# A change to a kernel

A Trainium2 kernel in raw Bass for eight cores. Each change is traced through the code before it is run; then its result is given, and at the end why.

## The inputs

From the reference program:

~~~python
kernel_name = 'mk_sandwich_d1_jaxref_1024_b5df21'
~~~

The reference program's inputs, by name, type and shape, before any split over the cores:

~~~text
L0_attn_x: float32 [4, 4096, 1024]
L0_attn_w_qkv: float32 [3072, 1024]
L0_attn_b_qkv: float32 [3072]
L0_attn_w_out: float32 [1024, 1024]
L0_attn_b_out: float32 [1024]
L0_attn_omega: float32 [2, 16, 64, 32]
L0_attn_quad_nodes: float32 [2]
L0_attn_quad_weights: float32 [2]
L0_ffn_rail_maker: float32 [4, 64, 16, 16]
L0_ffn_rail_up_proj: float32 [4, 64, 64, 16]
L0_ffn_w_cproj: float32 [1024, 16384]
~~~

## The kernel

This version passes the check below. Parts that the changes do not touch are left out, as marked.

~~~python
import numpy as np
from collections import Counter
from contextlib import ExitStack
import concourse.bass as bass
import concourse.mybir as mybir
from concourse.bass_utils import run_bass_kernel_spmd
F32 = mybir.dt.float32
BF16 = mybir.dt.bfloat16
AF = mybir.ActivationFunctionType
ALU = mybir.AluOpType
AP = bass.AP
B, T, DM = 4, 4096, 1024
NOWN = 2048
DB = 8
EPS = 1e-5
E20 = float(np.exp(np.float32(20.0)))
EM20 = float(np.exp(np.float32(-20.0)))
INV_SQRT32 = float(np.float32(1.0) / np.float32(np.sqrt(np.float32(32.0))))
NSCALE = float(2.0 ** 20)
LN_NS_HALF = float(10.0 * np.log(2.0))
NB, NC = 16, 8
NT = 16
NG = 16
STR = ([(g, tb) for tb in range(4) for g in range(2)]
       + [(g, tb) for g in range(2, NG - 2) for tb in range(4)]
       + [(g, tb) for tb in range(4) for g in range(NG - 2, NG)])
NSTR = len(STR)
LAST = NSTR - 1
NA = 6
SEMS = (
    "din", "deye", "dcst", "dcs2", "dwk0", "dwk1", "dwv0", "dwv1", "dwq", "dwo", "drt", "dbf", "dlo",
    "dxl0", "dxl1", "dxa0", "dxa1", "dao0", "dao1", "dai0", "dai1", "dxt0", "dxt1", "dx10", "dx11", "dl3",
    "dwc00", "dwc01", "dwc10", "dwc11", "dlt", "dxr0", "dxr1", "dxr2", "dxr3", "dout",
    "v_sv", "a_sv", "v_ini", "a_hi", "v_lo", "v_cst", "v_st1", "a_rs1", "v_lnx", "p_tx", "v_tx", "a_tx",
    "p_k", "a_zk", "a_sqk", "p_nk", "v_nk", "a_rnk", "p_mk", "v_znk", "a_fk", "v_fk",
    "p_tk", "v_tk", "p_q", "a_zq", "a_sqq", "p_nq", "v_nq", "a_rnq", "p_bq", "v_znq", "p_mq",
    "a_fq", "v_fq", "p_v", "a_v", "p_S", "a_S", "p_ks", "v_ks", "p_x", "v_A", "p_c", "v_ctx",
    "p_tc", "v_tc", "p_o", "a_o", "v_sh", "v_s2", "a_r2", "v_x1", "v_s3", "a_r3", "v_lt",
    "p_tl", "a_tl", "p_rb", "v_rb", "p_ra", "a_ge", "p_cp", "v_oa", "v_sf", "v_sm", "a_rf", "v_nmf",
    "a_ap", "v_fin",
)
HEADS = ((0, 6), (6, 12), (12, 16))
def p_order(b):
    if b < 0:
        return []
    if b == 0:
        return ([("TX", 0, 0), ("TX", 0, 1), ("K", 0, 0), ("K", 0, 1), ("TX", 1, 0), ("TX", 1, 1),
                 ("K", 1, 0), ("K", 1, 1), ("K", 0, 2), ("K", 0, 3), ("K", 1, 2), ("K", 1, 3)]
                + [("V", 0, 0), ("V", 0, 1), ("V", 1, 0), ("V", 1, 1), ("V", 0, 2), ("V", 0, 3)]
# ... lines 50 to 52 left out
    a, z = b - 1, b - 2
    own, inner, z_in = NC <= b < NB, a >= NC, z >= NC
    if b == NB - 1:
        return ([("K", b, 0), ("TK", a, 0), ("K", b, 1), ("TC", z, 1), ("TK", a, 1), ("K", b, 2),
# ... lines 57 to 109 left out
    if own:
        o += [("Q", b, 3)]
    if inner:
        o += [("C", a, 3), ("C", a, 4), ("O", a, 0), ("C", a, 5), ("O", a, 1)]
    return o
def f_order(b):
    a = b - 1
    own, inner = NC <= b < NB, a >= NC
    o = []
    if b == NB:
        return [("KS", a, 0)]
    if b == 0:
        return [u for h in range(2) for k in range(2)
                for u in (("NK", k, h), ("MK", k, 2 * h), ("MK", k, 2 * h + 1))]
    if b == 1:
        return [("KS", 0, 0)]
    if b == NC:
        return ([("NK", b, 0)] + [("MK", b, u) for u in range(4)] + [("KS", a, 0), ("NQ", b, 0),
                ("BQ", b, 0), ("BQ", b, 1), ("MQ", b, 0), ("MQ", b, 1)])
    if a > NC:
        o += [("BQ", a, 0), ("BQ", a, 1), ("MQ", a, 0), ("MQ", a, 1)]
    if inner:
        o += [("BQ", a, 2), ("BQ", a, 3), ("MQ", a, 2), ("MQ", a, 3)]
    if b < NC:
        o += [("NK", b, 0), ("MK", b, 0), ("MK", b, 1), ("NK", b, 1)]
    elif own:
        o += [("NK", b, 0), ("MK", b, 0), ("MK", b, 1)]
    if b < NB:
        o += [("MK", b, 2), ("MK", b, 3)]
    if b == NB - 1:
        return o + [("NQ", b, 0), ("KS", a, 0), ("BQ", b, 0), ("BQ", b, 1), ("MQ", b, 0), ("MQ", b, 1),
                    ("BQ", b, 2), ("BQ", b, 3), ("MQ", b, 2), ("KS", a, 1), ("MQ", b, 3)]
    if own or a >= 0 and b < NC or inner:
        o += [("KS", a, 0)]
    if inner and own:
        o += [("KS", a, 1)]
    if own:
        o += [("NQ", b, 0)]
    return o
P_USE = [u for b in range(-1, NB + 1) for u in p_order(b)]
F_USE = [u for b in range(NB + 1) for u in f_order(b)]
P_BANK = {u: i % 3 for i, u in enumerate(P_USE)}
F_BANK = {u: i % 2 for i, u in enumerate(F_USE)}
def v_count(b, j):
    if b < 2:
        return 4 * (j // 2) + 2 * b + j % 2 + 1
    return 4 * b + j + 1
def nk_count(b, h):
    return fk_count(b, h) if b < NC else NC + b + 1
def fk_count(b, h):
    return 2 * h + b + 1 if b < 2 else 2 * b + h + 1
def k_count(b, i):
    return 4 * (i // 2) + 2 * b + i % 2 + 1 if b < 2 else 4 * b + i + 1
def build_nc():
    nc = bass.Bass("TRN2", target_bir_lowering=False)
    def dram_in(name, shape):
        return nc.dram_tensor(name, list(shape), F32, kind="ExternalInput")
# ... lines 167 to 184 left out
    y_out = nc.dram_tensor("y_out", [NOWN, DM], F32, kind="ExternalOutput")
    x1_dr = nc.dram_tensor("x1_dr", [NOWN, DM], F32)
    ao_dr = nc.dram_tensor("ao_dr", [NOWN, DM], F32)
    ln3_dr = nc.dram_tensor("ln3_dr", [4 * 128, DM], BF16)
    es = ExitStack()
    with es:
        def sb(n, shp, dt):
            return es.enter_context(nc.sbuf_tensor(n, list(shp), dt))
# ... lines 193 to 202 left out
        onec = sb("onec", (128, 1), BF16)
# ... lines 204 to 228 left out
        rmt_bf = es_rmt.enter_context(nc.sbuf_tensor("rmt_bf", [16, 4096], BF16))
        es_rmt.close()
        xt = [sb("xt0", (128, DM), F32), sb("xt1", (128, DM), F32)]
        ai = [sb("ai0", (128, DM), F32), sb("ai1", (128, DM), F32)]
        lnt = [sb("lnt0", (128, DM), BF16), sb("lnt1", (128, DM), BF16)]
        S = {s: es.enter_context(nc.semaphore("sem_" + s)) for s in SEMS}
        with nc.psum_tensor("psS", [128, 512], F32) as psS, \
             nc.psum_tensor("psX", [128, 1024], F32) as psX, \
             nc.psum_tensor("psF0", [128, 512], F32) as psF0, \
             nc.psum_tensor("psF1", [128, 512], F32) as psF1, \
             nc.psum_tensor("psP0", [128, 512], F32) as psP0, \
             nc.psum_tensor("psP1", [128, 512], F32) as psP1, \
             nc.psum_tensor("psP2", [128, 512], F32) as psP2:
            psF, psP = [psF0, psF1], [psP0, psP1, psP2]
        with nc.psum_tensor("ps_below", [128, 5 * 512], F32), \
             nc.psum_tensor("psPt0", [128, 1024], BF16) as psPt0, \
             nc.psum_tensor("psPt1", [128, 1024], BF16) as psPt1, \
             nc.psum_tensor("psPt2", [128, 1024], BF16) as psPt2:
            psPt = [psPt0, psPt1, psPt2]
        psB = es.enter_context(nc.psum_tensor("psB", [128, 2048], F32))
        psZ = es.enter_context(nc.psum_tensor("psZ", [128, 2048], F32))
        es_attn = ExitStack()
        def sba(n, shp, dt):
            return es_attn.enter_context(nc.sbuf_tensor(n, list(shp), dt))
# ... lines 253 to 256 left out
        with nc.sbuf_tensor("qf_last", [128, 2048], BF16) as qf_last:
# ... lines 258 to 261 left out
        with nc.sbuf_tensor("ao2", [128, 512], F32) as ao2, \
             nc.sbuf_tensor("ao3", [128, 512], F32) as ao3:
# ... lines 264 to 268 left out
        kT = [sba("kT0", (128, 2048), BF16), sba("kT1", (128, 2048), BF16)]
# ... lines 270 to 274 left out
        def sbo(n, shp, dt):
            return es_own.enter_context(nc.sbuf_tensor(n, list(shp), dt))
# ... lines 277 to 289 left out
        def x_buf(b, tt):
            return xt[tt] if b == 1 else xl[tt]
        def q_feat(a):
            return qf if a < NB - 1 else qf_last
        def o_buf(a, j):
            return ao[j] if a == NB - 1 else ao[j % 2]
        es_own.close()
        with nc.sbuf_tensor("rut_bf", [16, 16384], BF16) as rut_bf:
            pass
        with nc.sbuf_tensor("bvo_f", [1, 2 * DM], F32) as bvo_f, \
             nc.sbuf_tensor("bvo_lo", [1, 2 * DM], BF16) as bvo_lo:
            pass
        es_attn.close()
        wc0 = sb("wc0", (128, 8 * 1024), BF16)
        l3 = [sb("l3_%d" % i, (128, 4 * 1024), BF16) for i in range(2)]
        wcb = [wc0, sb("wc1", (128, 8 * 1024), BF16)]
        l3 += [sb("l3_%d" % i, (128, 4 * 1024), BF16) for i in range(2, 4)]
        hb = [sb("h%d" % i, (128, 8 * 512), BF16) for i in range(3)]
        oacc = sb("oacc", (128, 16 * 1024), F32)
        x1t = [xt[0], ai[0], xt[1], ai[1]]
        def tensor_program(t):
            n = Counter()
            heldP, heldF = {}, {}
            def p_bank(use, freed, count):
                assert P_USE[n["P"]] == use
                n["P"] += 1
                k = P_BANK[use]
                if k in heldP:
                    t.wait_ge(S[heldP[k][0]], heldP[k][1])
                heldP[k] = (freed, count)
                return k
            def f_bank(use, freed, count):
                assert F_USE[n["F"]] == use
                n["F"] += 1
                k = F_BANK[use]
                if k in heldF:
                    t.wait_ge(S[heldF[k][0]], heldF[k][1])
                heldF[k] = (freed, count)
                return psF[k]
            def turn(bank, src):
                for db in range(DB):
                    m = t.transpose(psPt[bank][:, db * 128:(db + 1) * 128],
                                    src[:, db * 128:(db + 1) * 128], eye_bf[:, :])
                return m
            def tx(b, tt):
                freed = ("v_tx", 2 * b + tt + 1) if b <= NC + 1 else ("a_tx", 2 * (b - NC - 2) + tt + 1)
                k = p_bank(("TX", b, tt), *freed)
                t.wait_ge(S["v_lnx"], 2 * b + tt + 1)
                turn(k, lnx[tt]).then_inc(S["p_tx"], 1)
            def tk(a, c):
                k = p_bank(("TK", a, c), "v_tk", 2 * (a - NC) + c + 1)
                t.wait_ge(S["v_fk"], fk_count(a, 1))
                turn(k, kT[a % 2][:, c * 1024:c * 1024 + 1024]).then_inc(S["p_tk"], 1)
            def tc(a, c):
                k = p_bank(("TC", a, c), "v_tc", 2 * (a - NC) + c + 1)
                t.wait_ge(S["v_ctx"], 6 * (a - NC) + 3 * c + 3)
                turn(k, ctx[c]).then_inc(S["p_tc"], 1)
            def tl(k):
                bank = p_bank(("TL", 0, k), "a_tl", k + 1)
                t.wait_ge(S["v_lt"], k + 1)
                turn(bank, lnt[k % 2]).then_inc(S["p_tl"], 1)
            def proj(k, w, b, i, jj):
                for db in range(DB):
                    c = db * 1024 + (2 * i + jj) * 128
                    m = t.matmul(psP[k][:, jj * 256:(jj + 1) * 256], w[:, c:c + 128],
                                 AP(xT[b % 2], db * 128, [[2048, 128], [1024, 2], [1, 128]]),
                                 start=(db == 0), stop=(db == DB - 1))
                return m
# ... lines 358 to 372 left out
            def proj_q(b, i, jj):
                if jj == 0:
                    p_bank(("Q", b, i), "a_zq", 4 * (b - NC) + i + 1)
                    if b == NC and i == 0:
                        t.wait_ge(S["dwq"], 16)
                m = proj(P_BANK["Q", b, i], wq_bf, b, i, jj)
                if jj:
                    m.then_inc(S["p_q"], 1)
            def proj_v(b, j, part):
                oh, tt = j // 2, j % 2
                if part == 0:
                    p_bank(("V", b, j), "a_v", v_count(b, j))
                    if b == 0 and tt == 0:
                        t.wait_ge(S["dwv%d" % oh], 16)
                    if b == 0 and j == 0:
                        t.wait_ge(S["a_hi"], 1)
                        t.wait_ge(S["dlo"], 16)
                ps = psP[P_BANK["V", b, j]]
                for db in range(4 * part, 4 * part + 4):
                    t.matmul(ps[:, :], xT[b % 2][:, tt * 1024 + db * 128:tt * 1024 + db * 128 + 128],
                             wv_bf[:, db * 1024 + oh * 512:db * 1024 + oh * 512 + 512],
                             start=(db == 0), stop=False)
                if part:
                    t.matmul(ps[:, :], ones[:, :], biasrows[:, oh * 512:oh * 512 + 512],
                             start=False, stop=True).then_inc(S["p_v"], 1)
            def norm_k(b, h, halves):
                ps = f_bank(("NK", b, h), "v_nk", nk_count(b, h))
                t.wait_ge(S["a_sqk"], fk_count(b, halves[-1]))
                for hf in halves:
                    for tt in range(2):
                        for q in range(4):
                            sc, c = (4 * hf + q) * 256 + tt * 128, 16 * hf + 8 * tt + 2 * q
                            m = t.matmul(ps[:, c:c + 2], sq[:, sc:sc + 128], sel2_bf[:, :],
                                         start=True, stop=True)
                m.then_inc(S["p_nk"], 1)
            def om_k(b, u):
                h, tt = u // 2, u % 2
                ps = f_bank(("MK", b, u), "v_znk", k_count(b, u))
                t.wait_ge(S["a_zk"], k_count(b, 2 * h + 1))
                for q in range(4):
                    jb = 4 * h + q
                    m = t.matmul(ps[:, q * 128:(q + 1) * 128],
                                 zK[:, jb * 256 + tt * 128:jb * 256 + tt * 128 + 128],
                                 omega_bf[:, jb * 128:(jb + 1) * 128], start=True, stop=True)
                m.then_inc(S["p_mk"], 1)
            def norm_q(b):
                ps = f_bank(("NQ", b, 0), "v_nq", b - NC + 1)
                t.wait_ge(S["a_sqq"], 2 * (b - NC) + 2)
                for jb in range(8):
                    g = jb % 4
                    m = t.matmul(ps[32 * g:32 * g + 32, 0:256], selN_bf[:, jb * 32:jb * 32 + 32],
                                 sq[:, jb * 256:(jb + 1) * 256], start=(jb < 4), stop=(jb >= 4),
                                 tile_position=(0, 32 * g), skip_group_check=True)
                m.then_inc(S["p_nq"], 1)
            def spread(ps, rn, i):
                for jj in range(2):
                    jb = 2 * i + jj
                    m = t.matmul(ps[:, jj * 256:(jj + 1) * 256], selT_bf[:, jb * 128:(jb + 1) * 128],
                                 rn[:, :], start=True, stop=True)
                return m
            def spread_q(a, i):
                ps = f_bank(("BQ", a, i), "v_znq", 4 * (a - NC) + i + 1)
                t.wait_ge(S["a_rnq"], a - NC + 1)
                spread(ps, rnQ, i).then_inc(S["p_bq"], 1)
            def om(ps, zn, i):
                for jj in range(2):
                    jb = 2 * i + jj
                    c = (i % 2) * 512 + jj * 256
                    m = t.matmul(ps[:, jj * 256:(jj + 1) * 256], omega_bf[:, jb * 128:(jb + 1) * 128],
                                 zn[:, c:c + 256], start=True, stop=True)
                return m
            def om_q(a, i):
                ps = f_bank(("MQ", a, i), "a_fq", 4 * (a - NC) + i + 1)
                t.wait_ge(S["v_znq"], 4 * (a - NC) + i + 1)
                om(ps, znQ, i).then_inc(S["p_mq"], 1)
            def state(a, c):
                t.wait_ge(S["v_fk"], fk_count(a, 1))
                t.wait_ge(S["a_v"], v_count(a, 3))
                if a >= NC:
                    t.wait_ge(S["a_S"], 1 + 2 * (a - NC) + c)
                for p in range(8):
                    for hh in range(2):
                        kw = {} if hh == 0 else {"tile_position": (0, 64)}
                        kc = c * 1024 + p * 128 + hh * 64
                        vc = c * 1056 + (2 * p + hh) * 66
                        m = t.matmul(psS[hh * 64:hh * 64 + 64, p * 64:p * 64 + 64],
                                     kT[a % 2][:, kc:kc + 64], va[a % 2][:, vc:vc + 64],
                                     start=(a == 0 and c == 0 and p == 0), stop=True,
                                     skip_group_check=True, **kw)
                m.then_inc(S["p_S"], 1)
            def key_sums(a, c, chunks):
                n["ks"] += 1
                ps = f_bank(("KS", a, c), "v_ks", n["ks"])
                t.wait_ge(S["v_fk"], fk_count(a, 1))
                for p in range(8):
                    for cc in chunks:
                        kc = cc * 1024 + p * 128
                        m = t.matmul(ps[:, p:p + 1], kT[a % 2][:, kc:kc + 128], onec[:, :],
                                     start=(cc == chunks[0]), stop=(cc == chunks[-1]))
                m.then_inc(S["p_ks"], 1)
            def scores(a, c, h):
                k = 4 * (a - NC) + 2 * c + h
# ... lines 475 to 478 left out
                for pp in range(4):
                    s0 = (4 * h + pp) * 256 + c * 128
                    k0 = c * 1024 + (4 * h + pp) * 128
                    for hh in range(2):
                        kw = {} if hh == 0 else {"tile_position": (64, 0)}
                        m = t.matmul(psX[:, hh * 512 + pp * 128:hh * 512 + pp * 128 + 128],
                                     kf[hh * 64:hh * 64 + 64, k0:k0 + 128],
                                     q_feat(a)[hh * 64:hh * 64 + 64, s0:s0 + 128],
                                     start=True, stop=True, **kw)
                m.then_inc(S["p_x"], 1)
            def context(a, c, g):
                u = 6 * (a - NC) + 3 * c + g
                ps = psP[p_bank(("C", a, 3 * c + g), "v_ctx", u + 1)]
                t.wait_ge(S["v_A"], 4 * (a - NC) + 2 * c + (1 if g == 0 else 2))
                t.wait_ge(S["a_S"], 1 + 2 * (a - NC) + c)
                t.wait_ge(S["v_ks"], NC + 2 * (a - NC) + c)
                h0, h1 = HEADS[g]
                for p in range(h0 // 2, h1 // 2):
                    o = (2 * p - h0) * 65
                    t.matmul(ps[:, o:o + 130], q_feat(a)[:, p * 256 + c * 128:p * 256 + c * 128 + 128],
                             AP(S_sb, p * 132, [[1056, 128], [66, 2], [1, 65]]), start=True, stop=False)
                    for e in range(2):
                        ca = (p // 4) * 1024 + e * 512 + (p % 4) * 128
                        vc = c * 1056 + (2 * p + e) * 66
                        m = t.matmul(ps[:, o + 65 * e:o + 65 * e + 65], Am[:, ca:ca + 128],
                                     va[a % 2][:, vc:vc + 65], start=False, stop=(e == 1))
                m.then_inc(S["p_c"], 1)
# ... lines 506 to 579 left out
            proj_v(0, 3, 1)
            tx(2, 0)
            proj_v(1, 2, 0)
            proj_v(1, 2, 1)
            tx(2, 1)
            proj_v(1, 3, 0)
            proj_v(1, 3, 1)
            state(0, 0)
            state(0, 1)
            key_sums(0, 0, (0, 1))
            for b in range(2, NC):
                a = b - 1
                for i in range(3):
                    proj_k(b, i, 0)
                    proj_k(b, i, 1)
                proj_k(b, 3, 0)
                norm_k(b, 0, (0,))
                proj_k(b, 3, 1)
                proj_v(b, 0, 0)
# ... lines 599 to 607 left out
                tx(b + 1, 0)
                proj_v(b, 2, 1)
                om_k(b, 2)
                proj_v(b, 3, 0)
                om_k(b, 3)
                proj_v(b, 3, 1)
                tx(b + 1, 1)
                state(a, 0)
                state(a, 1)
                key_sums(a, 0, (0, 1))
            t.wait_ge(S["dcs2"], 16 * 4)
            b, a = NC, NC - 1
            for i in range(4):
                proj_k(b, i, 0)
                proj_k(b, i, 1)
            proj_q(b, 0, 0)
            proj_q(b, 0, 1)
            state(a, 0)
            proj_q(b, 1, 0)
# ... lines 627 to 629 left out
            proj_q(b, 2, 0)
            om_k(b, 1)
            state(a, 1)
            proj_q(b, 2, 1)
            om_k(b, 2)
            proj_q(b, 3, 0)
            proj_q(b, 3, 1)
            om_k(b, 3)
            proj_v(b, 0, 0)
            key_sums(a, 0, (0, 1))
            proj_v(b, 0, 1)
            norm_q(b)
            proj_v(b, 1, 0)
            proj_v(b, 1, 1)
            spread_q(b, 0)
            tx(b + 1, 0)
            proj_v(b, 2, 0)
            spread_q(b, 1)
            proj_v(b, 2, 1)
# ... lines 649 to 831 left out
            def rails_batch(k):
                st, b = k // 2, k % 2
                grp, tb = STR[st]
                c0 = grp * 8 + b * 4
                ps = psZ
                if k == 0:
                    ps = psB
                    t.wait_ge(S["dlt"], 16 * 4)
                    t.wait_ge(S["v_A"], 4 * NC)
                    t.wait_ge(S["a_S"], 1 + 2 * NC - 1)
                    t.wait_ge(S["v_ks"], NC + 2 * NC - 1)
                    t.wait_ge(S["a_fq"], 4 * NC)
                elif k == 1:
                    t.wait_ge(S["v_ctx"], 6 * NC)
                    t.wait_ge(S["v_tc"], 2 * NC)
                    t.wait_ge(S["a_o"], 4 * NC)
                else:
                    t.wait_ge(S["a_ge"], k)
                t.wait_ge(S["a_tl"], n["tl"])
                for rg in range(4):
# ... lines 852 to 858 left out
            def late_tl(k):
                t.wait_ge(S["a_ge"], n["ra"])
                t.wait_ge(S["v_lt"], k + 1)
                turn(0, lnt[k % 2]).then_inc(S["p_tl"], 1)
                n["tl"] = k + 1
            def c_proj(T, halves=(0, 1)):
# ... lines 865 to 904 left out
        def vector_program(v):
            def stats(dst, src, slot):
                v.bn_stats(st6[:, 12 * slot:12 * slot + 6], src[:, 0:512])
                v.bn_stats(st6[:, 12 * slot + 6:12 * slot + 12], src[:, 512:1024])
                v.drain()
                return v.bn_aggr(dst, st6[:, 12 * slot:12 * slot + 12])
            def ln1_stats(b, tt):
                if b == 1:
                    v.wait_ge(S["dxa%d" % tt], 16)
                else:
                    v.wait_ge(S["dxl%d" % tt], 16 * (b if b else 1))
                stats(mv1[:, 2 * tt:2 * tt + 2], x_buf(b, tt), tt).then_inc(S["v_st1"], 1)
            def ln1_apply(b, tt):
                v.wait_ge(S["a_rs1"], b + 1)
                if b:
                    v.wait_ge(S["p_tx"], 2 * (b - 1) + tt + 1)
                v.tensor_scalar(lnx[tt][:, :], x_buf(b, tt)[:, :], mv1[:, 2 * tt:2 * tt + 1],
                                rs1[:, 2 + tt:3 + tt], op0=ALU.subtract,
                                op1=ALU.mult).then_inc(S["v_lnx"], 1)
            def tx(b, tt):
                v.wait_ge(S["p_tx"], 2 * b + tt + 1)
                if b >= 2:
                    v.wait_ge(S["p_v"], v_count(b - 2, 3))
                v.tensor_copy(xT[b % 2][:, tt * 1024:tt * 1024 + 1024],
                              psPt[P_BANK["TX", b, tt]][:, :]).then_inc(S["v_tx"], 1)
            def tk(a, c):
                v.wait_ge(S["p_tk"], 2 * (a - NC) + c + 1)
                if a > NC:
                    v.wait_ge(S["p_x"], 4 * (a - NC))
                v.tensor_copy(kf[:, c * 1024:c * 1024 + 1024],
                              psPt[P_BANK["TK", a, c]][:, :]).then_inc(S["v_tk"], 1)
            def tc(a, c):
                v.wait_ge(S["p_tc"], 2 * (a - NC) + c + 1)
                if a > NC:
                    v.wait_ge(S["p_o"], 4 * (a - 1 - NC) + 2 * c + 2)
                v.tensor_copy(ctxT[c][:, :], psPt[P_BANK["TC", a, c]][:, :]).then_inc(S["v_tc"], 1)
            def norm_k(b, h, halves):
                c = slice(16 * halves[0], 16 * halves[-1] + 16)
                v.wait_ge(S["p_nk"], nk_count(b, h))
                v.tensor_scalar(nrmK[:, c], psF[F_BANK["NK", b, h]][:, c],
                                1e-24, NSCALE, op0=ALU.max, op1=ALU.mult).then_inc(S["v_nk"], 1)
            def norm_q(b):
                v.wait_ge(S["p_nq"], b - NC + 1)
                v.tensor_scalar(nrmQ[:, :], psF[F_BANK["NQ", b, 0]][:, 0:256], 1e-24, NSCALE,
                                op0=ALU.max, op1=ALU.mult).then_inc(S["v_nq"], 1)
            def zn_k(b, u):
                h, tt = u // 2, u % 2
                v.wait_ge(S["p_mk"], k_count(b, u))
                if tt == 0:
                    v.wait_ge(S["a_rnk"], nk_count(b, h))
                    if b or h:
                        v.wait_ge(S["a_fk"], fk_count(b, h) - 1)
                v.tensor_tensor(AP(pk, tt * 512, [[1024, 128], [64, 8], [1, 64]]),
                                AP(psF[F_BANK["MK", b, u]], 0, [[512, 128], [64, 8], [1, 64]]),
                                AP(rnK, 16 * h + 8 * tt, [[32, 128], [1, 8], [0, 64]]),
                                op=ALU.mult).then_inc(S["v_znk"], 1)
            def zn_q(a, i):
                u = 4 * (a - NC) + i
                v.wait_ge(S["p_bq"], u + 1)
                if u >= 2:
                    v.wait_ge(S["p_mq"], u - 1)
                v.tensor_tensor(znQ[:, (i % 2) * 512:(i % 2) * 512 + 512], zQ[:, i * 512:i * 512 + 512],
                                psF[F_BANK["BQ", a, i]][:, :], op=ALU.mult).then_inc(S["v_znq"], 1)
            def feat_k(b, h):
                v.wait_ge(S["a_fk"], fk_count(b, h))
                if h == 0 and b >= 2:
                    v.wait_ge(S["p_S"], 2 * (b - 1))
                    v.wait_ge(S["p_ks"], b - 1 if b - 2 < NC else NC + 2 * (b - 1 - NC))
                v.tensor_scalar(eK[:, :], eK[:, :], E20, EM20, op0=ALU.min, op1=ALU.max)
                v.drain()
                v.tensor_tensor(AP(kT[b % 2], h * 512, [[2048, 128], [1024, 2], [1, 512]]),
                                AP(sK, 0, [[1024, 128], [512, 2], [1, 512]]),
                                AP(eK, 0, [[1024, 128], [512, 2], [1, 512]]),
                                op=ALU.mult).then_inc(S["v_fk"], 1)
            def feat_q(a, i):
                v.wait_ge(S["a_fq"], 4 * (a - NC) + i + 1)
                if NC < a < NB - 1 and i == 0:
                    v.wait_ge(S["p_c"], 6 * (a - NC))
                e = eQ[:, (i % 2) * 512:(i % 2) * 512 + 512]
                s = sQ[:, (i % 2) * 512:(i % 2) * 512 + 512]
                v.tensor_scalar(e, e, E20, EM20, op0=ALU.min, op1=ALU.max)
                v.drain()
                v.tensor_tensor(q_feat(a)[:, i * 512:i * 512 + 512], s, e,
                                op=ALU.mult).then_inc(S["v_fq"], 1)
            def key_sums(a, c, k):
                v.wait_ge(S["p_ks"], k)
                v.tensor_tensor(kc_run[:, :], kc_run[:, :], psF[F_BANK["KS", a, c]][:, 0:8], op=ALU.add)
                v.drain()
                v.tensor_copy(AP(S_sb, 64, [[1056, 64], [132, 8]]), kc_run[0:64, :])
                v.tensor_copy(AP(S_sb, 64 * 1056 + 130, [[1056, 64], [132, 8]]),
                              kc_run[64:128, :]).then_inc(S["v_ks"], 1)
            def mask(a, c, h):
                k = 4 * (a - NC) + 2 * c + h
                v.wait_ge(S["p_x"], k + 1)
                if k >= 2:
                    v.wait_ge(S["p_c"], 6 * (a - NC) + 3 * (c - 1) + (2 if h == 0 else 3))
                v.tensor_tensor(AP(Am, h * 1024, [[2048, 128], [128, 8], [1, 128]]),
                                AP(psX, 0, [[1024, 128], [128, 8], [1, 128]]),
                                AP(tri_bf, 0, [[128, 128], [0, 8], [1, 128]]),
                                op=ALU.mult).then_inc(S["v_A"], 1)
            def context(a, c, g):
                u = 6 * (a - NC) + 3 * c + g
                h0, h1 = HEADS[g]
                nh = h1 - h0
                ps = psP[P_BANK["C", a, 3 * c + g]]
                v.wait_ge(S["p_c"], u + 1)
                if a > NC and g == 0:
                    v.wait_ge(S["p_tc"], 2 * (a - 1 - NC) + c + 1)
                v.tensor_scalar(dnm[:, 0:nh], AP(ps, 64, [[512, 128], [65, nh]]), 1e-6, None, op0=ALU.max)
                v.drain()
                v.reciprocal(dnm[:, 6:6 + nh], dnm[:, 0:nh])
                v.drain()
                v.tensor_tensor(AP(ctx[c], h0 * 64, [[DM, 128], [64, nh], [1, 64]]),
                                AP(ps, 0, [[512, 128], [65, nh], [1, 64]]),
                                AP(dnm, 6, [[12, 128], [1, nh], [0, 64]]),
                                op=ALU.mult).then_inc(S["v_ctx"], 1)
            def o_stats(a, j):
                hh, oh = 4 * (a - NC) + j, j % 2
                k = hh // 2
                v.wait_ge(S["a_o"], hh + 1)
                if oh == 0 and k:
                    v.drain()
                v.bn_stats(st2[:, 6 * oh:6 * oh + 6], o_buf(a, j)[:, :]).then_inc(S["v_sh"], 1)
                if oh:
                    v.drain()
                    v.bn_aggr(mv2[:, 2 * k:2 * k + 2], st2[:, 0:12]).then_inc(S["v_s2"], 1)
            def out_resid(k):
                r = k % 2
                v.wait_ge(S["a_r2"], k + 1)
                v.wait_ge(S["dai%d" % r], 16 * (k // 2 + 1))
                v.wait_ge(S["dxt%d" % r], 16 * (k // 2 + 1))
                v.scalar_tensor_tensor(xt[r][:, :], ai[r][:, :], rs2[:, NT + k:NT + k + 1], xt[r][:, :],
                                       op0=ALU.mult, op1=ALU.add).then_inc(S["v_x1"], 1)
                v.tensor_tensor(cm2[:, k:k + 1], mv2[:, 2 * k:2 * k + 1], rs2[:, NT + k:NT + k + 1],
                                op=ALU.mult)
            def out_stats(k):
                v.drain()
                stats(mv3[:, 2 * (k % 2):2 * (k % 2) + 2], xt[k % 2], k % 2).then_inc(S["v_s3"], 1)
            def out_norm(k):
                tt = k % 2
                v.wait_ge(S["a_r3"], k + 1)
                if k >= 2:
                    v.wait_ge(S["p_tl"], k - 1)
                v.tensor_scalar(lnt[tt][:, :], xt[k % 2][:, :], mv3[:, 2 * tt:2 * tt + 1],
                                rs3[:, 2 + tt:3 + tt], op0=ALU.subtract,
                                op1=ALU.mult).then_inc(S["v_lt"], 1)
            def rails_build(r):
                v.wait_ge(S["p_rb"], r + 1)
                v.tensor_tensor(AP(railsM, r * 1024, [[4096, 128], [128, 8], [1, 128]]),
                                AP(psX, 0, [[1024, 128], [128, 8], [1, 128]]),
                                AP(diagmask_bf, 0, [[128, 128], [0, 8], [1, 128]]),
                                op=ALU.mult).then_inc(S["v_rb"], 1)
            v.memset(small_f[:, 0:12], 1.0)
# ... lines 1058 to 1085 left out
            v.tensor_tensor(bvo_lo[:, :], bvo_f[:, :], biasrows[0:1, :],
                            op=ALU.subtract).then_inc(S["v_lo"], 1)
            v.wait_ge(S["a_sv"], 1)
            v.tensor_scalar(svecs[:, 6:9], small_f[:, 0:3], INV_SQRT32, None, op0=ALU.mult)
# ... lines 1090 to 1108 left out
            norm_k(1, 1, (1,))
            feat_k(0, 1)
            ln1_apply(2, 0)
            ln1_apply(2, 1)
            zn_k(1, 2)
            zn_k(1, 3)
            tx(2, 0)
            tx(2, 1)
            feat_k(1, 1)
            key_sums(0, 0, 1)
            for b in range(2, NC):
                a = b - 1
                ln1_stats(b + 1, 0)
                ln1_stats(b + 1, 1)
                norm_k(b, 0, (0,))
                zn_k(b, 0)
                zn_k(b, 1)
                ln1_apply(b + 1, 0)
                ln1_apply(b + 1, 1)
                if 2 <= b < 6:
                    rails_build(b - 2)
                norm_k(b, 1, (1,))
                tx(b + 1, 0)
                feat_k(b, 0)
                zn_k(b, 2)
                zn_k(b, 3)
                tx(b + 1, 1)
                key_sums(a, 0, b)
                feat_k(b, 1)
            b, a = NC, NC - 1
            ln1_stats(b + 1, 0)
            ln1_stats(b + 1, 1)
            norm_k(b, 0, (0, 1))
            zn_k(b, 0)
            zn_k(b, 1)
            ln1_apply(b + 1, 0)
            ln1_apply(b + 1, 1)
            feat_k(b, 0)
            zn_k(b, 2)
            zn_k(b, 3)
            key_sums(a, 0, NC)
            norm_q(b)
            zn_q(b, 0)
            tx(b + 1, 0)
            zn_q(b, 1)
            tx(b + 1, 1)
            feat_k(b, 1)
            for b in range(NC + 1, NB - 1):
                a, z = b - 1, b - 2
                z_in = z >= NC
                ks = NC + 2 * (a - NC)
                k = b - NC - 2
                tk(a, 0)
                if z_in:
                    zn_q(a, 0)
                    zn_q(a, 1)
                    tc(z, 1)
                tk(a, 1)
                if k >= 1:
                    out_norm(k - 1)
# ... lines 1169 to 1201 left out
                    out_stats(k)
                context(a, 1, 0)
                context(a, 1, 1)
                context(a, 1, 2)
                o_stats(a, 0)
                key_sums(a, 1, ks + 2)
                norm_q(b)
                o_stats(a, 1)
            b, a, z = NB - 1, NB - 2, NB - 3
            ks = NC + 2 * (a - NC)
            tk(a, 0)
            zn_q(a, 0)
            zn_q(a, 1)
            tc(z, 1)
            tk(a, 1)
            out_norm(4)
            feat_q(a, 0)
            zn_q(a, 2)
            feat_q(a, 1)
# ... lines 1221 to 1261 left out
            o_stats(z, 1)
            out_stats(5)
            mask(a, 0, 1)
            context(a, 0, 0)
            o_stats(z, 2)
            out_norm(5)
            mask(a, 1, 0)
            context(a, 0, 1)
            context(a, 0, 2)
            key_sums(a, 0, NC + 2 * (a - NC) + 1)
            mask(a, 1, 1)
            tc(a, 0)
            o_stats(z, 3)
            context(a, 1, 0)
            context(a, 1, 1)
            context(a, 1, 2)
            out_resid(6)
            tc(a, 1)
            o_stats(a, 0)
# ... lines 1281 to 1288 left out
            def add_x1(tile, h0, h1):
                r = tile % 4
                c = tile * 1024
                v.wait_ge(S["a_ap"], tile + 1 if tile < NT - 1 else tile + h0 // 512 + 1)
                v.wait_ge(S["dxr%d" % r], 16 * (tile // 4 + 1))
                v.tensor_tensor(oacc[:, c + h0:c + h1], oacc[:, c + h0:c + h1], x1t[r][:, h0:h1],
                                op=ALU.add).then_inc(S["v_fin"], 1)
            def last_stats(tile):
                r = tile % 4
                v.drain()
                stats(mvf[:, 2 * r:2 * r + 2], oacc[:, tile * 1024:(tile + 1) * 1024],
                      tile % 2).then_inc(S["v_sf"], 1)
            def last_bias4(tb):
                v.wait_ge(S["a_rf"], tb + 1)
                v.tensor_tensor(smf[:, 0:4], AP(mvf, 0, [[8, 128], [2, 4]]), rsf[:, 4:8], op=ALU.mult)
                v.drain()
                v.scalar_tensor_tensor(rsf[:, 8:12], smf[:, 0:4], -1.0, cm2[:, 4 * tb:4 * tb + 4],
                                       op0=ALU.mult, op1=ALU.subtract).then_inc(S["v_nmf"], 4)
            def last_bias(tile):
                r = tile % 4
                v.wait_ge(S["a_rf"], 3 + r + 1)
                v.scalar_tensor_tensor(rsf[:, 8 + r:9 + r], smf[:, 4 + r:5 + r], rsf[:, 4 + r:5 + r],
                                       cm2[:, tile:tile + 1], op0=ALU.mult,
                                       op1=ALU.subtract).then_inc(S["v_nmf"], 1)
            for T in range(NSTR * 4):
                grp, tb = STR[T // 4]
# ... lines 1315 to 1335 left out
                else:
                    v.tensor_tensor(acc, acc, part, op=ALU.add).then_inc(S["v_oa"], 1)
                if grp == NG - 1:
                    last_stats(tile)
# ... lines 1340 to 1361 left out
        def scalar_program(a_):
            a = a_
            def rstd(ready, count, var, tmp, out, done, eps=EPS):
                a.wait_ge(S[ready], count)
                a.activation(tmp, var, AF.Ln, bias=EPS)
                a.drain()
                a.activation(out, tmp, AF.Exp, scale=-0.5).then_inc(S[done], 1)
            def ln1_rstd(b):
                rstd("v_st1", 2 * b + 2, AP(mv1, 1, [[4, 128], [2, 2]]), rs1[:, 0:2], rs1[:, 2:4], "a_rs1")
            def evict(z, ps, i, col):
                for jj in range(2):
                    c = i * 512 + jj * 256
                    m = a.activation(z[:, c:c + 256], ps[:, jj * 256:jj * 256 + 256], AF.Identity,
                                     bias=bqkv_sb[:, col + 2 * i + jj:col + 1 + 2 * i + jj])
                return m
            def tx(b, tt):
                a.wait_ge(S["p_tx"], 2 * b + tt + 1)
                if b - 2 == NC:
                    a.wait_ge(S["p_v"], 4 * (b - 2) + 4)
                else:
                    a.wait_ge(S["p_q"], 4 * (b - 2 - NC) + 4)
                a.copy(xT[b % 2][:, tt * 1024:tt * 1024 + 1024],
                       psPt[P_BANK["TX", b, tt]][:, :]).then_inc(S["a_tx"], 1)
            def evict_k(b, i):
                a.wait_ge(S["p_k"], k_count(b, i))
                if b:
                    a.wait_ge(S["p_mk"], k_count(b - 1, 2 * (i // 2) + 1))
                evict(zK, psP[P_BANK["K", b, i]], i, 8).then_inc(S["a_zk"], 1)
            def evict_q(b, i):
                a.wait_ge(S["p_q"], 4 * (b - NC) + i + 1)
                if b > NC:
                    a.wait_ge(S["v_znq"], 4 * (b - NC - 1) + i + 1)
                evict(zQ, psP[P_BANK["Q", b, i]], i, 0).then_inc(S["a_zq"], 1)
            def square_k(b, j):
                a.drain()
                if b > NC:
                    a.wait_ge(S["p_nq"], b - NC)
                elif b:
                    a.wait_ge(S["p_nk"], nk_count(b - 1, j))
                a.activation(sq[:, j * 1024:j * 1024 + 1024], zK[:, j * 1024:j * 1024 + 1024],
                             AF.Square).then_inc(S["a_sqk"], 1)
            def square_q(b, j):
                a.drain()
                a.wait_ge(S["p_nk"], nk_count(b, 0))
                a.activation(sq[:, j * 1024:j * 1024 + 1024], zQ[:, j * 1024:j * 1024 + 1024],
                             AF.Square).then_inc(S["a_sqq"], 1)
            def inv_k(b, h, halves):
                c = slice(16 * halves[0], 16 * halves[-1] + 16)
                a.wait_ge(S["v_nk"], nk_count(b, h))
                a.activation(nrmK[:, c], nrmK[:, c], AF.Ln)
                a.drain()
                a.activation(rnK[:, c], nrmK[:, c], AF.Exp, scale=-0.5,
                             bias=cst_b[:, 2:3]).then_inc(S["a_rnk"], 1)
            def inv_q(b):
                a.wait_ge(S["v_nq"], b - NC + 1)
                a.activation(nrmQ[:, :], nrmQ[:, :], AF.Ln)
                a.drain()
                a.activation(rnQ[:, :], nrmQ[:, :], AF.Exp, scale=-0.5,
                             bias=cst_b[:, 2:3]).then_inc(S["a_rnq"], 1)
            def feat_k(b, h):
                a.wait_ge(S["v_znk"], k_count(b, 2 * h + 1))
                if b or h:
                    a.wait_ge(S["v_fk"], fk_count(b, h) - 1)
                w = 9 if b < NC else 6
                for r in range(2):
                    e, q, x = (AP(y, 32 * r, [[1024, 128], [64, 16], [1, 32]]) for y in (eK, sK, pk))
                    a.activation(e, x, AF.Exp, bias=svecs[:, 4 + r:5 + r], scale=svecs[:, 1 + r:2 + r])
                    m = a.activation(q, x, AF.Square, scale=svecs[:, w + 1 + r:w + 2 + r])
                m.then_inc(S["a_fk"], 1)
# ... lines 1431 to 1440 left out
            def evict_v(b, j):
                oh, tt = j // 2, j % 2
                a.wait_ge(S["p_v"], v_count(b, j))
                a.copy(AP(va[b % 2], tt * 1056 + oh * 528, [[2 * 1056, 128], [66, 8], [1, 64]]),
                       AP(psP[P_BANK["V", b, j]], 0, [[512, 128], [64, 8], [1, 64]])
                       ).then_inc(S["a_v"], 1)
            def state(count):
                a.wait_ge(S["p_S"], count)
                if count > 2 * NC:
                    a.wait_ge(S["p_c"], 3 * (count - 2 * NC))
                a.copy(AP(S_sb, 0, [[1056, 64], [132, 8], [1, 64]]),
                       AP(psS, 0, [[512, 64], [64, 8], [1, 64]]))
                a.copy(AP(S_sb, 64 * 1056 + 66, [[1056, 64], [132, 8], [1, 64]]),
                       AP(psS, 64 * 512, [[512, 64], [64, 8], [1, 64]])).then_inc(S["a_S"], 1)
            def evict_o(q, j):
                hh, oh = 4 * (q - NC) + j, j % 2
                a.wait_ge(S["p_o"], hh + 1)
                if hh >= 2 and hh < 4 * NC - 2:
                    a.wait_ge(S["v_sh"], hh - 1)
                    a.wait_ge(S["dao%d" % oh], 16 * (hh // 2))
                a.copy(o_buf(q, j)[:, :], psP[P_BANK["O", q, j]][:, :]).then_inc(S["a_o"], 1)
            def rstd2(k):
                rstd("v_s2", k + 1, mv2[:, 2 * k + 1:2 * k + 2], rs2[:, k:k + 1],
                     rs2[:, NT + k:NT + k + 1], "a_r2")
            def rstd3(k):
                tt = k % 2
                rstd("v_s3", k + 1, mv3[:, 2 * tt + 1:2 * tt + 2], rs3[:, tt:tt + 1],
                     rs3[:, 2 + tt:3 + tt], "a_r3")
            def rstd3_two(k):
                a.wait_ge(S["v_s3"], k + 2)
                a.activation(rs3[:, 0:2], AP(mv3, 1, [[4, 128], [2, 2]]), AF.Ln, bias=EPS)
                a.drain()
                a.activation(rs3[:, 2:4], rs3[:, 0:2], AF.Exp, scale=-0.5).then_inc(S["a_r3"], 2)
# ... lines 1474 to 1685 left out
            def last_rstd4(tb):
                a.wait_ge(S["v_sf"], 4 * tb + 4)
                a.activation(rsf[:, 0:4], AP(mvf, 1, [[8, 128], [2, 4]]), AF.Ln, bias=EPS)
                a.drain()
                a.activation(rsf[:, 4:8], rsf[:, 0:4], AF.Exp, scale=-0.5).then_inc(S["a_rf"], 1)
# ... lines 1691 to 1700 left out
            def last_apply(tile, h0, h1):
                r = tile % 4
                acc = oacc[:, tile * 1024 + h0:tile * 1024 + h1]
                a.wait_ge(S["v_nmf"], tile + 1)
                a.activation(acc, acc, AF.Identity, bias=rsf[:, 8 + r:9 + r],
                             scale=rsf[:, 4 + r:5 + r]).then_inc(S["a_ap"], 1)
            for T in range(NSTR * 4):
                if T % 2 and T // 2 + 2 < 2 * NSTR:
# ... lines 1709 to 1727 left out
        def tok(dr, k):
            return AP(dr, k * 128 * DM, [[DM, 128], [1, DM]])
        def sync_program(s):
# ... lines 1731 to 1734 left out
            def x_load(b, tt):
                s.wait_ge(S["v_lnx"], 2 * ((b - 1) if b > 2 else 0) + tt + 1)
                src = tok(x_carry, 2 * b + tt) if b < NC else tok(x_own, 2 * (b - NC) + tt)
                s.dma_start(xl[tt][:, :], src).then_inc(S["dxl%d" % tt], 16)
            def spill(a, j):
                hh, oh = 4 * (a - NC) + j, j % 2
                s.wait_ge(S["a_o"], hh + 1)
                s.dma_start(AP(ao_dr, (hh // 2) * 128 * DM + oh * 512, [[DM, 128], [1, 512]]),
                            o_buf(a, j)[:, :]).then_inc(S["dao%d" % oh], 16)
# ... lines 1744 to 1773 left out
            for k in range(NT):
                s.wait_ge(S["v_fin"], k + 1)
                if k == NT - 1:
                    s.dma_start(AP(y_out, k * 128 * DM, [[DM, 128], [1, 512]]),
                                oacc[:, k * 1024:k * 1024 + 512]).then_inc(S["dout"], 16)
                    s.wait_ge(S["v_fin"], k + 2)
                    s.dma_start(AP(y_out, k * 128 * DM + 512, [[DM, 128], [1, 512]]),
                                oacc[:, k * 1024 + 512:k * 1024 + 1024]).then_inc(S["dout"], 16)
# ... lines 1782 to 1786 left out
        def gpsimd_program(g):
            def wpart(w, col, db0, ndb):
                return (AP(w, db0 * 1024, [[DB * 1024, 128], [1024, ndb], [1, 1024]]),
                        AP(wqkvT, db0 * 128 * 3072 + col, [[3072, 128], [128 * 3072, ndb], [1, 1024]]))
# ... lines 1791 to 1813 left out
            def wc_load(grp):
                for h in range(2):
                    g.dma_start(AP(wcb[grp % 2], h * 4096, [[8 * 1024, 128], [1024, 4], [1, 1024]]),
                                AP(wcT, (2 * grp + h) * 512 * 1024,
                                   [[1024, 128], [128 * 1024, 4], [1, 1024]])
                                ).then_inc(S["dwc%d%d" % (grp % 2, h)], 16)
            def tile_in(k):
                r = k % 2
                if k >= 2:
                    g.wait_ge(S["v_x1"], k - 1)
                g.wait_ge(S["dao0"], 16 * (k + 1))
                g.wait_ge(S["dao1"], 16 * (k + 1))
                g.dma_start(ai[r][:, :], tok(ao_dr, k)).then_inc(S["dai%d" % r], 16)
                if k >= 2:
                    g.wait_ge(S["dx1%d" % r], 16 * (k // 2))
                    g.wait_ge(S["v_lt"], k - 1)
                g.dma_start(xt[r][:, :], tok(x_own, k)).then_inc(S["dxt%d" % r], 16)
            def tile_out(k):
                g.wait_ge(S["v_x1"], k + 1)
                g.dma_start(tok(x1_dr, k), xt[k % 2][:, :]).then_inc(S["dx1%d" % (k % 2)], 16)
            def turned_out(k):
                g.wait_ge(S["a_tl"], k + 1)
                g.dma_start(tok(ln3_dr, k), stg[:, :]).then_inc(S["dl3"], 16)
            g.wait_ge(S["v_rb"], 4)
            tile_in(0)
            tile_in(1)
            for k in range(NA):
                tile_out(k)
                if k == 5:
                    g.wait_ge(S["p_q"], 4 * NC)
                    wc_load(1)
                tile_in(k + 2)
                if k < 4:
# ... lines 1847 to 1866 left out
_NC_CACHE = {}
def _get_nc():
    if "nc" not in _NC_CACHE:
        _NC_CACHE["nc"] = build_nc()
    return _NC_CACHE["nc"]
# ... lines 1872 to 1948 left out
~~~

## The check

Each version is built for the chip and then run in the instruction-level simulator with its race detector on. The run must end, and the outputs must be finite and agree with the reference within bounds. A version can fail by a data race, a semaphore race, a deadlock, NaN or inf, wrong values, a read of memory that it has not written, or a refusal by the build. The simulator fills memory that was never written with NaN and refuses most reads of bytes that still belong to an earlier tile.

## Change 1, to the kernel above

~~~diff
--- before.py
+++ after.py
@@ -37,7 +37,7 @@
     "a_fq", "v_fq", "p_v", "a_v", "p_S", "a_S", "p_ks", "v_ks", "p_x", "v_A", "p_c", "v_ctx",
     "p_tc", "v_tc", "p_o", "a_o", "v_sh", "v_s2", "a_r2", "v_x1", "v_s3", "a_r3", "v_lt",
     "p_tl", "a_tl", "p_rb", "v_rb", "p_ra", "a_ge", "p_cp", "v_oa", "v_sf", "v_sm", "a_rf", "v_nmf",
-    "a_ap", "v_fin",
+    "a_ap", "v_fin", "g_ks",
 )
 HEADS = ((0, 6), (6, 12), (12, 16))
 def p_order(b):
@@ -122,7 +122,7 @@
         return [u for h in range(2) for k in range(2)
                 for u in (("NK", k, h), ("MK", k, 2 * h), ("MK", k, 2 * h + 1))]
     if b == 1:
-        return [("KS", 0, 0)]
+        return []
     if b == NC:
         return ([("NK", b, 0)] + [("MK", b, u) for u in range(4)] + [("KS", a, 0), ("NQ", b, 0),
                 ("BQ", b, 0), ("BQ", b, 1), ("MQ", b, 0), ("MQ", b, 1)])
@@ -139,7 +139,7 @@
     if b == NB - 1:
         return o + [("NQ", b, 0), ("KS", a, 0), ("BQ", b, 0), ("BQ", b, 1), ("MQ", b, 0), ("MQ", b, 1),
                     ("BQ", b, 2), ("BQ", b, 3), ("MQ", b, 2), ("KS", a, 1), ("MQ", b, 3)]
-    if own or a >= 0 and b < NC or inner:
+    if inner:
         o += [("KS", a, 0)]
     if inner and own:
         o += [("KS", a, 1)]
@@ -307,6 +307,7 @@
         hb = [sb("h%d" % i, (128, 8 * 512), BF16) for i in range(3)]
         oacc = sb("oacc", (128, 16 * 1024), F32)
         x1t = [xt[0], ai[0], xt[1], ai[1]]
+        ksum = ai[0]
         def tensor_program(t):
             n = Counter()
             heldP, heldF = {}, {}
@@ -460,6 +461,15 @@
                                      start=(a == 0 and c == 0 and p == 0), stop=True,
                                      skip_group_check=True, **kw)
                 m.then_inc(S["p_S"], 1)
+            def carry_sums():
+                n["ks"] += 1
+                ps = f_bank(("KS", NC - 1, 0), "v_ks", 1)
+                t.wait_ge(S["g_ks"], NC + 1)
+                for p in range(8):
+                    for hl in range(2):
+                        m = t.matmul(ps[:, p:p + 1], lnt[hl][:, p * 128:p * 128 + 128], onec[:, :],
+                                     start=(hl == 0), stop=(hl == 1))
+                m.then_inc(S["p_ks"], 1)
             def key_sums(a, c, chunks):
                 n["ks"] += 1
                 ps = f_bank(("KS", a, c), "v_ks", n["ks"])
@@ -491,7 +501,7 @@
                 ps = psP[p_bank(("C", a, 3 * c + g), "v_ctx", u + 1)]
                 t.wait_ge(S["v_A"], 4 * (a - NC) + 2 * c + (1 if g == 0 else 2))
                 t.wait_ge(S["a_S"], 1 + 2 * (a - NC) + c)
-                t.wait_ge(S["v_ks"], NC + 2 * (a - NC) + c)
+                t.wait_ge(S["v_ks"], 1 + 2 * (a - NC) + c)
                 h0, h1 = HEADS[g]
                 for p in range(h0 // 2, h1 // 2):
                     o = (2 * p - h0) * 65
@@ -586,7 +596,6 @@
             proj_v(1, 3, 1)
             state(0, 0)
             state(0, 1)
-            key_sums(0, 0, (0, 1))
             for b in range(2, NC):
                 a = b - 1
                 for i in range(3):
@@ -614,7 +623,6 @@
                 tx(b + 1, 1)
                 state(a, 0)
                 state(a, 1)
-                key_sums(a, 0, (0, 1))
             t.wait_ge(S["dcs2"], 16 * 4)
             b, a = NC, NC - 1
             for i in range(4):
@@ -636,7 +644,7 @@
             proj_q(b, 3, 1)
             om_k(b, 3)
             proj_v(b, 0, 0)
-            key_sums(a, 0, (0, 1))
+            carry_sums()
             proj_v(b, 0, 1)
             norm_q(b)
             proj_v(b, 1, 0)
@@ -839,7 +847,7 @@
                     t.wait_ge(S["dlt"], 16 * 4)
                     t.wait_ge(S["v_A"], 4 * NC)
                     t.wait_ge(S["a_S"], 1 + 2 * NC - 1)
-                    t.wait_ge(S["v_ks"], NC + 2 * NC - 1)
+                    t.wait_ge(S["v_ks"], 1 + 2 * NC - 1)
                     t.wait_ge(S["a_fq"], 4 * NC)
                 elif k == 1:
                     t.wait_ge(S["v_ctx"], 6 * NC)
@@ -969,7 +977,10 @@
                 v.wait_ge(S["a_fk"], fk_count(b, h))
                 if h == 0 and b >= 2:
                     v.wait_ge(S["p_S"], 2 * (b - 1))
-                    v.wait_ge(S["p_ks"], b - 1 if b - 2 < NC else NC + 2 * (b - 1 - NC))
+                    if b - 2 < NC:
+                        v.wait_ge(S["g_ks"], b - 1)
+                    else:
+                        v.wait_ge(S["p_ks"], 1 + 2 * (b - 1 - NC))
                 v.tensor_scalar(eK[:, :], eK[:, :], E20, EM20, op0=ALU.min, op1=ALU.max)
                 v.drain()
                 v.tensor_tensor(AP(kT[b % 2], h * 512, [[2048, 128], [1024, 2], [1, 512]]),
@@ -1045,6 +1056,8 @@
                 v.wait_ge(S["a_r3"], k + 1)
                 if k >= 2:
                     v.wait_ge(S["p_tl"], k - 1)
+                else:
+                    v.wait_ge(S["p_ks"], 1)
                 v.tensor_scalar(lnt[tt][:, :], xt[k % 2][:, :], mv3[:, 2 * tt:2 * tt + 1],
                                 rs3[:, 2 + tt:3 + tt], op0=ALU.subtract,
                                 op1=ALU.mult).then_inc(S["v_lt"], 1)
@@ -1115,7 +1128,6 @@
             tx(2, 0)
             tx(2, 1)
             feat_k(1, 1)
-            key_sums(0, 0, 1)
             for b in range(2, NC):
                 a = b - 1
                 ln1_stats(b + 1, 0)
@@ -1133,7 +1145,6 @@
                 zn_k(b, 2)
                 zn_k(b, 3)
                 tx(b + 1, 1)
-                key_sums(a, 0, b)
                 feat_k(b, 1)
             b, a = NC, NC - 1
             ln1_stats(b + 1, 0)
@@ -1146,7 +1157,7 @@
             feat_k(b, 0)
             zn_k(b, 2)
             zn_k(b, 3)
-            key_sums(a, 0, NC)
+            key_sums(a, 0, 1)
             norm_q(b)
             zn_q(b, 0)
             tx(b + 1, 0)
@@ -1156,7 +1167,7 @@
             for b in range(NC + 1, NB - 1):
                 a, z = b - 1, b - 2
                 z_in = z >= NC
-                ks = NC + 2 * (a - NC)
+                ks = 1 + 2 * (a - NC)
                 k = b - NC - 2
                 tk(a, 0)
                 if z_in:
@@ -1208,7 +1219,7 @@
                 norm_q(b)
                 o_stats(a, 1)
             b, a, z = NB - 1, NB - 2, NB - 3
-            ks = NC + 2 * (a - NC)
+            ks = 1 + 2 * (a - NC)
             tk(a, 0)
             zn_q(a, 0)
             zn_q(a, 1)
@@ -1834,6 +1845,21 @@
             def turned_out(k):
                 g.wait_ge(S["a_tl"], k + 1)
                 g.dma_start(tok(ln3_dr, k), stg[:, :]).then_inc(S["dl3"], 16)
+            for b in range(NC):
+                g.wait_ge(S["v_fk"], fk_count(b, 1))
+                for c in range(2):
+                    if b == 0 and c == 0:
+                        g.tensor_copy(ksum[:, :], kT[0][:, 0:1024])
+                        continue
+                    g.drain()
+                    m = g.tensor_tensor(ksum[:, :], ksum[:, :],
+                                        kT[b % 2][:, c * 1024:c * 1024 + 1024], op=ALU.add)
+                m.then_inc(S["g_ks"], 1)
+            g.drain()
+            g.tensor_copy(lnt[0][:, :], ksum[:, :])
+            g.drain()
+            g.tensor_tensor(lnt[1][:, :], ksum[:, :], lnt[0][:, :],
+                            op=ALU.subtract).then_inc(S["g_ks"], 1)
             g.wait_ge(S["v_rb"], 4)
             tile_in(0)
             tile_in(1)
~~~

### Trace

1. The diff, hunk by hunk.
 - `SEMS` gains `g_ks`.
 - `f_order(1)` loses `("KS", 0, 0)`. The general branch keeps `("KS", a, 0)` only `if inner`. Both alter `F_USE` and `F_BANK`.
 - `ksum = ai[0]`: an F32 name for an existing [128, 1024] buffer.
 - New `carry_sums()` on PE: F bank, `lnt[0]`, `lnt[1]`, `g_ks`, `p_ks`.
 - PE `context`: `v_ks` target `NC + ...` becomes `1 + ...`.
 - PE `key_sums(0, ...)` and `key_sums(a, ...)` for b = 2..7 are removed; the call at b = NC becomes `carry_sums()`.
 - `rails_batch(0)`: `v_ks` target 23 becomes 16.
 - Vector `feat_k`: waits on `g_ks` or on a rebased `p_ks`.
 - `out_norm`: for k < 2, a wait on `p_ks` 1.
 - Vector `key_sums` calls for a = 0..6 are removed; at b = NC the count is 1; `ks` is rebased in two places.
 - Pool: a loop sums `kT` into `ksum`, then splits it into `lnt[0]` and `lnt[1]`.

2. F bank order. The removed uses are KS for a = 0 (in `f_order(1)`) and a = 1..6 (b = 2..7), seven in all. `f_order(NC)` still has `("KS", 7, 0)` between `("MK", 8, 3)` and `("NQ", 8, 0)`. On PE, `om_k(b, 3)` comes first, then `carry_sums()`, then `norm_q(b)`, so the assert in `f_bank` holds. For b = 9..14 `inner` is true, so KS stays. Seven fewer uses flip the parity of later banks, but PE and Vector both look the bank up in `F_BANK`. At the end `rails_batch(0)` waits for the last frees of either bank (`a_fq` 32, `v_ks`), so parity does not matter there.

3. Is the Pool sum right? `feat_k` writes `kT[b % 2]` at `h*512` with `[1024, 2]`, so column `c*1024 + feature` is one token tile. First trip, b = 0: wait `v_fk` >= `fk_count(0, 1)` = 3, copy columns 0:1024, drain, add 1024:2048, `g_ks` = 1. Middle trip, b = 3: `v_fk` >= 8, two drained adds, `g_ks` = 4. Last trip, b = 7: `v_fk` >= 16, `g_ks` = 8. The split then makes hi and lo and `g_ks` = 9, which is the `NC + 1` that `carry_sums` awaits. A bf16 hi plus bf16 lo keeps about 16 bits, and the ones matmul sums the partitions as `key_sums` did. All operands are in SBUF, so the Trainium skill's rule that GpSimd cannot reach PSUM is kept.

4. Can Vector overwrite `kT` while Pool reads it? `feat_k(2, 0)` waits `g_ks` >= 1 (block 0 read); `feat_k(9, 0)` waits `g_ks` >= 8 (block 7 read). The increment sits on the c = 1 add, and the c = 0 read is drained before it. For b = 10 the wait is `p_ks` >= 1 + 2*(9 - 8) = 3: one carry plus two for block 8. That closes the reuse.

5. `ksum` and `lnt` against their other users. `tile_in(0)` loads `ai[0]` after `dao0` >= 16. That spill follows `a_o`, `p_o`, the contexts of block 8, hence `v_ks` >= 1, `p_ks` >= 1 and `g_ks` >= 9; the last Pool read of `ksum` is behind it. `out_norm(0)` and `out_norm(1)` wait `p_ks` >= 1 before writing `lnt`, and that count is raised after the carry matmuls that read it. `rmt_bf` is freed just before `xt0` and takes 8192 bytes per partition, the size of `xt0` plus `xt1`; whether `es_rmt` holds more is in left-out lines and is not guessed.

6. `p_ks` and `v_ks` totals after the change. Before, PE made one call for each of blocks 0..7 (8), two for each of blocks 8..14 (14), and one for block 15, total 23. That agrees with the old `NC + 2 * NC - 1` = 23. Eight calls become one, so the total is 1 + 14 + 1 = 16, which agrees with the new `1 + 2 * NC - 1` = 16. `context(8, 0, g)` waits `v_ks` >= 1 and `context(8, 1, g)` waits 2; `context(15, 1, g)` waits 1 + 14 + 1 = 16. The PE side is consistent.

7. Does every Vector `key_sums` call pass a rebased count? At b = NC it is `key_sums(a, 0, 1)`. In the loop for b = 9..14, `ks = 1 + 2 * (a - NC)`, so a = 8 gives `key_sums(a, 1, ks + 2)` = 3, matching the second sum of block 8. The b = NB - 1 section has the new `ks` = 1 + 12 = 13 for a = 14, and its counts 14 and 15 would follow.

8. One printed call remains, in the closing Vector section after `context(a, 0, 2)`:
 `key_sums(a, 0, NC + 2 * (a - NC) + 1)`.
 No hunk touches it: the diff goes from the hunk at `ks = 1 + 2 * (a - NC)` for NB - 1 straight to the Pool hunk. Its form does not use `ks`. With a = 15 it passes 8 + 14 + 1 = 23. Vector `key_sums` opens with `v.wait_ge(S["p_ks"], k)`, so Vector waits for `p_ks` >= 23. Were a only 14 there, the value would still be 21.

9. Can `p_ks` reach 23? Its increments are in `key_sums` and `carry_sums`. The passing version's maximum was 23 by the count of step 6, and the diff removes eight increments and adds one. The maximum is 16. PE in turn needs that Vector step: `context(15, 1, g)` awaits `v_ks` >= 16, the increment that the blocked call would make. So `v_ks` stays at 15, PE stops in `context(15, 1, 0)`, and Vector stays at the wait. No other engine raises either semaphore in the printed code.

10. Could something fail earlier? The new Pool operations are each separated by a drain where they depend on one another; `lnt[0]` is drained before `lnt[1]` is made. The semaphore `g_ks` has only Pool increments, in queue order. Nothing in steps 2 to 6 gives a race or a wrong value ahead of the stop.

11. Weighing. The unrebased count 23 against a final `p_ks` of 16 is certain on every schedule, and halts Vector and then PE in block 15, before any output is stored. An alias of `ai[0]` with an unseen `es_rmt` tensor is only a possibility. The forecast is a hang.

Verdict before the run: it deadlocks (chance of passing: 3 in 100).

### Result

The version deadlocked.

~~~text
DeadlockException: Deadlock detected!
simulate(): machine quiescent with 5 timeline(s) still parked — deadlock:
  Core 0: DVE is stuck at I-13511 (EventSemaphore, just before kernel.py:1002): sem_p_ks (Sem175) is 16 and must be >= 23. Everything found on this core that adds to it has run; PE I-6104 (Matmult, kernel.py:480) is the last in program order.
  Core 0: SP is stuck at I-16588 (EventSemaphore, just before kernel.py:1753): sem_a_o (Sem184) is 28 and must be >= 29. ACT I-15820 (TensorCopy, kernel.py:1472) would add 1, but comes 7 instructions after I-15813, where ACT is stuck; 3 more instructions would add to it.
  Core 0: PE is stuck at I-6129 (EventSemaphore, just before kernel.py:508): sem_v_ks (Sem176) is 15 and must be >= 16. DVE I-13515 (TensorCopy, kernel.py:1005) would add 1, but comes 4 instructions after I-13511, where DVE is stuck.
  Core 0: PL is stuck at I-16788 (EventSemaphore, just before kernel.py:1844): sem_v_x1 (Sem188) is 6 and must be >= 7. DVE I-13548 (TensorScalarPtr, kernel.py:1047) would add 1, but comes 37 instructions after I-13511, where DVE is stuck; 9 more instructions would add to it.
  Core 0: ACT is stuck at I-15813 (EventSemaphore, just before kernel.py:1377): sem_v_s2 (Sem186) is 13 and must be >= 14. DVE I-13525 (BNStatsAggregate, kernel.py:1041) would add 1, but comes 14 instructions after I-13511, where DVE is stuck; 2 more instructions would add to it.
~~~

## Trying a fix

Steps 8 and 9 found this fault: DVE's line shows `sem_p_ks` at 16 against 23, and PE's shows `sem_v_ks` at 15 against 16. A repair must rebase the closing `key_sums` count from `NC` to 1, giving 1 + 14 + 1 = 16. No other printed count keeps the old base.

~~~diff
--- before.py
+++ after.py
@@ -1280,5 +1280,5 @@
             context(a, 0, 1)
             context(a, 0, 2)
-            key_sums(a, 0, NC + 2 * (a - NC) + 1)
+            key_sums(a, 0, 1 + 2 * (a - NC) + 1)
             mask(a, 1, 1)
             tc(a, 0)
~~~

The closing call waits for 16, exactly the count that PE's last `key_sums` gives, so `v_ks` reaches 16 and both `context(15, 1, g)` and `rails_batch(0)` can go on. No buffer or semaphore is added. The flipped F bank parity first meets `psB` and `psZ` after this point, but the waits of `rails_batch(0)` on `a_fq` and `v_ks` cover both banks. The output comparison has not yet been reached, and the split into two bf16 parts should be accurate enough. A pass is likely. Chance of passing: 92 in 100.

The patched version passed the check.

The pass confirms that 16 is the count for the closing call, and that nothing the stop had hidden fails in the simulator; the patched version was not run on a chip. The patch cures the fault: Vector still waits for block 15's key sums before it reads their bank, with no extra order and nothing of the change given up. No printed line shows another place to mend.

## Why change 1 failed

The rule is the code's arithmetic: a wait above the total of all increments never ends. In the starting kernel this line was right, because the eight carry-phase sums on PE took the total up to what it asked. The Trainium skill's page "Debugging Trainium Hangs" lists unsatisfiable semaphore waits as a cause of hangs, so a chip would hang too (not run).

The trace in hindsight. The forecast of a deadlock was right, and steps 8 and 9 decided it. Step 5 left open what else `es_rmt` holds, and step 8 left a at 15 or 14; the printed count settles a = 15. The patched version differs from the failing one only in that count, so the `ai[0]` and `lnt` reuse, the Pool sums and the shifted F banks of steps 2 to 6 passed the simulator.

To carry over. When a change removes increments from a cumulative semaphore, recompute every wait on it, searching for all callers that pass a count, including epilogue calls that spell the formula out instead of using the rebased variable.
